# A change to a kernel

A Trainium2 kernel in raw Bass. Each change is traced through the code before it is run; then its result is given, and at the end why.

## The inputs

From the reference program:

~~~python
kernel_name = 'mk_gnn_preln_d4_gnn_r16_9c8155'
~~~

The reference program's inputs, by name, type and shape:

~~~text
x: float32 [3125, 64]
src: int32 [100000]
dst: int32 [100000]
edge_attr_64: float32 [100000, 64]
L0_gnn_W: float32 [8, 64, 64]
L0_gnn_a: float32 [8, 128, 1]
L0_gnn_merge_kernel: float32 [512, 64]
L1_gnn_w1_l: float32 [64, 64]
L1_gnn_b1: float32 [64]
L1_gnn_w1_r: float32 [64, 64]
L1_gnn_w2_l: float32 [64, 64]
L1_gnn_b2: float32 [64]
L1_gnn_w2_r: float32 [64, 64]
L2_gnn_W: float32 [64, 128]
L2_gnn_b: float32 [64]
L3_gnn_W_att: float32 [64, 512]
L3_gnn_att_src: float32 [8, 64]
L3_gnn_att_dst: float32 [8, 64]
L3_gnn_bias_att: float32 [64]
L3_gnn_W1: float32 [64, 128]
L3_gnn_b1: float32 [128]
L3_gnn_W2: float32 [128, 64]
L3_gnn_b2: float32 [64]
L3_gnn_ln1_g: float32 [64]
L3_gnn_ln1_b: float32 [64]
L3_gnn_ln2_g: float32 [64]
L3_gnn_ln2_b: float32 [64]
~~~

## The kernel

This version passes the check below. Parts that the changes do not touch are left out, as marked.

~~~python
import math
from contextlib import ExitStack
import concourse.bass as bass
from concourse import mybir
from concourse.bass import OrderedEngineSet
F32 = mybir.dt.float32
BF16 = mybir.dt.bfloat16
F16 = mybir.dt.float16
I32 = mybir.dt.int32
ALU = mybir.AluOpType
ACT = mybir.ActivationFunctionType
AX = mybir.AxisListType
N, E, F, H = 3125, 100000, 64, 8
P = 125
W = N // P
T = 4
U = 8
G = E // (P * T)
ROWS = 100
EACH = E // ROWS
HALVES = EACH // (P * T)
# ... lines 22 to 24 left out
KV = G + V - 1
# ... lines 26 to 31 left out
WIDE = 112
# ... lines 33 to 38 left out
RING = 12
# ... lines 40 to 42 left out
NW = W * BLK // J
# ... lines 44 to 46 left out
GROUP = 4
# ... lines 48 to 53 left out
WIDEST = 7
PAIR = 2
IN_BANK = 4
# ... lines 57 to 59 left out
PART = 64
NP = -(-TILES // PART)
RING3 = 320
R3 = F + 1 + H
# ... lines 64 to 68 left out
        self.eng, self.sem, self.n = eng, sem, 0
# ... lines 70 to 74 left out
    last = steps // u - 1
# ... lines 76 to 84 left out
    with nc.Fori(1, last, 1, engines=OrderedEngineSet([eng.engine]), hint_back_edge=True) as q:
# ... lines 86 to 89 left out
def over(ap, shape):
    return ap.to_broadcast(list(shape))
# ... lines 92 to 104 left out
class Scope:
# ... lines 106 to 109 left out
    def sb(self, name, shape, dt=F32):
        return self.stack.enter_context(self.nc.sbuf_tensor(f"{self.tag}_{name}", shape, dt))
    def ps(self, name, shape=(128, 512)):
        return self.stack.enter_context(self.nc.psum_tensor(f"{self.tag}_{name}", list(shape), F32))
    def sem(self, name):
        return self.shared.take()
    def sems(self, name, n):
        return [self.sem(f"{name}{i}") for i in range(n)]
    def pool_dma_sems(self, name, n):
        return [self.stack.enter_context(self.nc.semaphore(f"{self.tag}_{name}{i}")) for i in range(n)]
# ... lines 120 to 122 left out
        last = v.tensor_copy(table[32 * i:32 * i + 1, :], windows[32 * i:32 * i + 1, i * each:(i + 1) * each])
# ... lines 124 to 126 left out
        self.nc, self.engine, self.kind, self.words, self.count, self.last = nc, engine, kind, words, count, -1
    def window(self, k):
        assert k == self.last + 1
        self.last = k
# ... lines 131 to 145 left out
def norm_scratch(s):
    s.mean, s.var, s.root = s.sb("mean", [P, W]), s.sb("var", [P, W]), s.sb("root", [P, W])
    s.cen, s.sq = s.sb("cen", [P, W, F]), s.sb("sq", [P, W, F])
    s.var_ready, s.root_ready, s.norms = s.sem("var_ready"), s.sem("root_ready"), 0
def layer_norm(nc, own, s, x, y, relu=True):
    v = nc.vector
    own(v.tensor_reduce(s.mean[:, :], x, AX.X, ALU.add))
    own(v.tensor_scalar(s.mean[:, :], s.mean[:, :], 1.0 / F, None, ALU.mult))
    own(v.tensor_tensor(s.cen[:, :, :], x, over(s.mean[:, :].unsqueeze(2), (P, W, F)), ALU.subtract))
    own(v.tensor_tensor(s.sq[:, :, :], s.cen[:, :, :], s.cen[:, :, :], ALU.mult))
# ... lines 156 to 170 stand in the diff
def set_up(nc, m, io):
    with ExitStack() as stack:
        s = Scope(nc, stack, "setup", m.shared)
        loaded, made, iota_made = s.sem("loaded"), s.sem("made"), s.sem("iota_made")
        ints = s.sb("ints", [P, P], I32)
# ... lines 176 to 216 left out
def order_edges(nc, m):
    with ExitStack() as stack:
        s = Scope(nc, stack, "order", m.shared)
        finish, done = s.sb("finish", [ROWS, HALVES]), s.sb("done", [ROWS, HALVES, KV])
# ... lines 221 to 231 left out
        own_sem, to_pe, from_pe = s.sem("dve_step"), s.sem("operands_ready"), s.sem("sums_ready")
        ps = s.ps("sums")
# ... lines 234 to 236 left out
        def _(dve):
            own = Own(dve, own_sem)
# ... lines 239 to 279 left out
        def _(act):
            for i in range(T):
                act.wait_ge(codes_ready, i + 1)
                nc.scalar.activation(t.src_code[:, i, :], code_ps[i][0:P, 0:KV], ACT.Copy).then_inc(codes_copied, 1)
# ... lines 284 to 306 left out
class Count:
# ... lines 308 to 315 left out
        self.ps = [s.ps(f"count_ps{i}", (128, 2, 512)) for i in range(2)]
# ... lines 317 to 322 left out
    def sp(self, sp):
        nc, m = self.nc, self.m
        def store(q, j, place):
# ... lines 326 to 328 left out
            for lo, hi in ((0, WIDE), (WIDE, P)):
                sp.dma_start(row[lo:hi, :], self.sum[j % DEEP][lo:hi, :, :].rearrange("p a c -> p (a c)")).then_inc(self.sum_out[j % DEEP], 16)
# ... lines 331 to 335 left out
    def values(self, table, k, n, count=UV):
# ... lines 337 to 340 left out
    def dve(self, dve):
        nc, m, v = self.nc, self.m, self.nc.vector
        def add(q, j):
            k, b = UV * q + j, j % 2
            dve.wait_ge(self.count_ready, k + 1)
            if early(q, j, 1):
                v.tensor_copy(self.sum[0][:, :, :], self.ps[0][0:P, :, 0:CW // 2]).then_inc(self.sum_ready, 1)
# ... lines 348 to 366 left out
    def act(self, act):
        nc, m = self.nc, self.m
        def step(q, j):
            k, b = UV * q + j, j % 2
            for t in range(T):
                last = nc.scalar.activation(self.off[b][:, t, :], m.node_iota[:, :], ACT.Abs,
                                            bias=m.fine.src_code[:, t, bass.ds(k, 1)])
            last.then_inc(self.off_ready, 1)
            if not early(q, j, 2):
                act.wait_ge(self.count_ready, k - 1)
            act.wait_ge(self.off_ready, k + 1)
            nc.scalar.activation(self.src_hot[b][:, :, :], self.off[b][:, :, :], ACT.Relu, scale=-1.0,
                                 bias=m.ones[0:P, 0:1]).then_inc(self.src_hot_ready, 1)
        rounds(nc, act, step, None, KV, UV)
# ... lines 381 to 395 left out
class Tables:
    def __init__(self, nc, s, m):
# ... lines 398 to 400 left out
        self.vec, self.h_turned = s.sb("vec", [F, 2 * H]), m.arena[0:F, used:used + N]
        self.score_rows = m.arena[0:H, used + N:used + 3 * N].rearrange("h (a n) -> h a n", a=2)
        self.ps_t = [s.ps(f"turned{i}") for i in range(2)]
        self.ps_v, self.ps_s = s.ps("vec_ps"), s.ps("score_ps")
        self.own_sem = s.sem("dve_step")
        self.h_ready, self.turned, self.copied = s.sem("h_ready"), s.sem("turned"), s.sem("copied")
        self.vec_ready, self.vec_copied = s.sem("vec_ready"), s.sem("vec_copied")
        self.scores_ready, self.rows_ready, self.rows_copied = s.sem("scores_ready"), s.sem("rows_ready"), s.sem("rows_copied")
        self.written = s.sem("written")
        self.chunks = (W + 3) // 4
    def write(self, block, count):
        nc, m, s = self.nc, self.m, self.s
        @block.vector
        def _(dve):
            own = Own(dve, self.own_sem)
            v = nc.vector
            layer_norm(nc, own, s, m.x[:, :, :], m.h[:, :, :])
            v.memset(s.mean[:, 0:1], 0.0).then_inc(self.h_ready, 1)
            dve.wait_ge(self.vec_ready, 1)
            v.tensor_copy(self.vec[:, :], self.ps_v[0:F, 0:2 * H]).then_inc(self.vec_copied, 1)
            dve.wait_ge(self.scores_ready, 1)
# ... lines 422 to 475 left out
def attend(nc, m, tag):
    blocks = [(p, w0, n) for p in range(0, H, PAIR) for w0, n in BLOCKS]
    steps = [(b, w) for b in range(len(blocks)) for w in range(W)]
    with ExitStack() as stack:
        s = Scope(nc, stack, tag, m.shared)
        size, used = WIDEST * P, 0
        z, near, raw, laid = [], [], [], []
# ... lines 483 to 490 left out
        inv = s.sb("inv", [P, PAIR, WIDEST])
# ... lines 492 to 495 left out
        h_ready, laid_out, added, bent, raised = (s.sem(n) for n in ("h_ready", "laid_out", "added", "bent", "raised"))
# ... lines 497 to 508 left out
        def _(sp):
            def load_near(b):
                p, w0, n = blocks[b]
# ... lines 512 to 516 left out
            def load_raw(k):
                b, w = steps[k]
                p, w0, n = blocks[b]
# ... lines 520 to 532 left out
        def _(pool):
# ... lines 534 to 538 left out
            def gather(b):
                p, w0, n = blocks[b]
# ... lines 541 to 559 left out
        def _(dve):
            v = nc.vector
            def add(k):
# ... lines 563 to 567 left out
                rows = near_rows(b)
# ... lines 569 to 573 left out
            def weigh(k):
# ... lines 575 to 577 left out
                for c in range(2):
                    lo, hi = per * c * P, min(per * (c + 1), n) * P
# ... lines 580 to 642 left out
        def _(pe):
# ... lines 644 to 656 left out
            def add_up(k):
# ... lines 658 to 662 left out
                for c in range(-(-n // IN_BANK)):
                    lo, hi = c * IN_BANK * P, min((c + 1) * IN_BANK, n) * P
# ... lines 665 to 680 left out
            pe.wait_ge(h_ready, 1)
# ... lines 682 to 692 left out
        self.chunks = [(w, min(AT_ONCE, W - w)) for w in range(0, W, AT_ONCE)]
# ... lines 694 to 703 left out
        self.sb = [arena[:, i, :, :] for i in range(HELD)]
# ... lines 705 to 710 left out
        for lo, hi in ((0, WIDE), (WIDE, P)):
# ... lines 712 to 714 left out
def count_sum(nc, m, tag, turn_no, with_tiles=False):
    held = m.held
    order = range(held.first[turn_no], held.first[turn_no] + held.per)
    chunks = [held.chunks[held.order[x]] for x in order]
    with ExitStack() as stack:
# ... lines 720 to 722 left out
        ps = [s.ps(f"ps{i}") for i in range(2)]
        turned_ps = [s.ps(f"turned_ps{i}") for i in range(2)]
        h_ready, sums_ready, sums_copied, turned, done = (
            s.sem(n) for n in ("h_ready", "sums_ready", "sums_copied", "turned", "done"))
# ... lines 727 to 742 left out
        def _(dve):
            nc.vector.memset(h_one[:, :, F:F + 1], 1.0)
            nc.vector.tensor_copy(h_one[:, :, 0:F], m.h[:, :, :]).then_inc(h_ready, 1)
            for c, (w, n) in enumerate(chunks):
# ... lines 747 to 752 left out
                dve.wait_ge(turned, c + 1)
                nc.vector.tensor_copy(m.acc[:, w:w + n, 0:F + 1], turned_ps[c % 2][0:P, 0:n * (F + 1)].rearrange(
                    "p (w f) -> p w f", f=F + 1)).then_inc(done, 1)
        @block.scalar
        def _(act):
            for c, (w, n) in enumerate(chunks):
                act.wait_ge(sums_ready, c + 1)
                if c >= 2:
                    act.wait_ge(turned, c - 1)
                nc.scalar.activation(sums[c % 2][:, 0:n * P], ps[c % 2][0:F + 1, 0:n * P], ACT.Copy).then_inc(sums_copied, 1)
        @block.tensor
        def _(pe):
            def turn(c):
                w, n = chunks[c]
                pe.wait_ge(sums_copied, c + 1)
                if c >= 2:
                    pe.wait_ge(done, c - 1)
# ... lines 770 to 772 left out
                last.then_inc(turned, 1)
            pe.wait_ge(h_ready, 1)
# ... lines 775 to 792 left out
class Tiles:
# ... lines 794 to 797 left out
        self.bounds, self.last = s.sb("bounds", [TILE, W - 1]), s.sb("last_of_tile", [TILE, TB])
        self.flags, self.finish = s.sb("flags", [TILE, TB, W - 1]), s.sb("finish", [TILE, TB])
        self.index_i, self.index = s.sb("index_i", [TILE, TB], I32), s.sb("index", [TILE, TB])
        self.done = [s.sb(f"done{b}", [TILE, KT]) for b in range(TB)]
        self.tile_f, self.window_f = s.sb("tile_f", [TILE, KT]), s.sb("window_f", [TILE, KT])
        self.src_ps = s.ps("src_ps", (128, 2, 512))
        self.ps = s.ps("tiles_ps", (128, 2, 512))
# ... lines 805 to 808 left out
    def gpsimd(self, pool):
        g = self.nc.gpsimd
        g.memset(self.src_i[:, :, :], 0).then_inc(self.cleared, 1)
        g.memset(self.dst_i[:, :, :], -1).then_inc(self.cleared, 1)
        g.iota(self.index_i[:, :], pattern=[[TILE, TB]], base=0, channel_multiplier=1).then_inc(self.cleared, 1)
# ... lines 814 to 826 left out
        own = Own(dve, self.step)
        self.own = own
# ... lines 829 to 856 left out
        v, m, own = self.nc.vector, self.m, self.own
# ... lines 858 to 877 left out
    def relate(self, dve):
# ... lines 879 to 882 left out
        self.own(v.scalar_tensor_tensor(rel, window, -float(P), self.ps[:, :, 0:KT // 2], ALU.mult, ALU.add))
def tile_sum(nc, m, tag, edge_attr):
    rounds_n, batches = -(-STEPS2 // U), (TILES + U - 1) // U
    with ExitStack() as stack:
        s = Scope(nc, stack, tag, m.shared)
        rows = s.sb("rows", [TILE, RING, U, F])
        attr = s.sb("attr", [TILE, RING, U, F])
        hot = [s.sb(f"hot{i}", [TILE, U, P]) for i in range(4)]
        sum_ps = [s.ps(f"sum_ps{i}") for i in range(4)]
        hot_ready, msg_ready, sums_ready, acc_ready, zeroed = (
            s.sem(n) for n in ("hot_ready", "msg_ready", "sums_ready", "acc_ready", "zeroed"))
# ... lines 894 to 899 stand in the diff
        def steps_of(r):
            return range(U * r, min(U * r + U, STEPS2))
        def finished(b):
            return b - RING + 4
        @block.sync
        def _(sp):
            for b in range(batches):
                if b == RING:
                    windows3.load(sp)
                if b == 4 * RING:
                    windows3.fill(sp)
# ... lines 911 to 913 left out
                whole = n if b + 1 < batches else n - 1
                first = b * U * TILE
                sp.dma_start(attr[:, b % RING, 0:whole, :], edge_attr[first:first + whole * TILE, :].rearrange(
                    "(t e) f -> e t f", e=TILE)).then_inc(attr_in[b % RING], 16)
                if whole < n:
# ... lines 919 to 927 stand in the diff
                    k = U * b + t
                    pool.indirect_dma_start(rows[:, b % RING, t, :], None, m.hidden_rows[:, :],
                                            bass.IndirectOffsetOnAxis(ap=m.tile_src[:, k:k + 1], axis=0)
                                            ).then_inc(rows_in[b % RING], 16)
        @block.vector
        def _(dve):
            v, unpack = nc.vector, Unpack(nc, nc.vector, mybir.EngineType.DVE, m.tile_words, W)
            def one_hot(r):
                if r >= 4:
                    dve.wait_ge(sums_ready, r - 3)
                v.tensor_tensor(hot[r % 4][:, :, :], over(m.tile_rel[:, U * r:U * r + U].unsqueeze(2), (TILE, U, P)),
                                over(m.node_row[:, :].unsqueeze(1), (TILE, U, P)), ALU.is_equal).then_inc(hot_ready, 1)
            def messages(b):
                dve.wait_ge(rows_in[b % RING], m.rows_base[b % RING] + 16 * U * (b // RING) + 16 * tiles_of(b))
                dve.wait_ge(attr_in[b % RING], 16 * (b // RING + 1) + (16 if b + 1 == batches else 0))
                v.tensor_tensor(rows[:, b % RING, :, :], rows[:, b % RING, :, :], attr[:, b % RING, :, :],
                                ALU.mult).then_inc(msg_ready, 1)
            def accumulate(r):
                dve.wait_ge(sums_ready, r + 1)
                for k in steps_of(r):
                    window = unpack.window(k)
                    if k:
                        dve.wait_ge(acc_ready, k)
                    here, j = m.acc[:, bass.ds(window, 1), 0:F], k - U * r
                    v.tensor_tensor(here, here, sum_ps[r % 4][0:P, j * F:(j + 1) * F].unsqueeze(1),
                                    ALU.add).then_inc(acc_ready, 1)
# ... lines 954 to 959 stand in the diff
                if r == 20:
                    windows3.select(dve)
                if r == 24:
                    windows3.relate(dve)
                if r + 1 < rounds_n:
                    one_hot(r + 1)
                if r + 1 < batches:
                    messages(r + 1)
                accumulate(r)
# ... lines 969 to 974 stand in the diff
                if r == 21:
                    windows3.pick_keys(pe)
                pe.wait_ge(hot_ready, r + 1)
                if r < batches:
# ... lines 979 to 981 left out
                flat = rows[:, :, :, :].rearrange("p b t f -> p (b t) f")
                for k in steps_of(r):
                    j, place = k - U * r, unpack.place(k, unpack.window(k), U * RING)
                    last = nc.tensor.matmul(sum_ps[r % 4][0:P, j * F:(j + 1) * F], hot[r % 4][:, j, :],
                                            flat[:, bass.ds(place, 1), :].rearrange("p a f -> p (a f)"),
# ... lines 987 to 990 left out
class Dense:
    def __init__(self, nc, s, m, ps_t, ps_o, tag):
        self.nc, self.m, self.ps_t, self.ps_o = nc, m, ps_t, ps_o
        self.turned_sb = s.sb(f"{tag}_sb", [128, W * P])
        self.ready, self.turned = s.sem(f"{tag}_in_ready"), s.sem(f"{tag}_turned")
        self.copied, self.out_ready = s.sem(f"{tag}_copied"), s.sem(f"{tag}_out")
        self.chunks = (W + 3) // 4
    def pe_turn(self, pe, cat, width):
        pe.wait_ge(self.ready, 1)
        for c in range(self.chunks):
            if c >= 2:
                pe.wait_ge(self.copied, c - 1)
            for w in range(4 * c, min(4 * c + 4, W)):
                o = (w % 4) * P
                last = self.nc.tensor.transpose(self.ps_t[c % 2][0:width, o:o + P], cat[:, w, 0:width], self.m.ident[0:P, 0:P])
            last.then_inc(self.turned, 1)
    def pe_out(self, pe, width, weight):
        pe.wait_ge(self.copied, self.chunks)
        for w in range(W):
            last = self.nc.tensor.matmul(self.ps_o[w // 8][0:P, (w % 8) * F:(w % 8 + 1) * F],
                                         self.turned_sb[0:width, w * P:(w + 1) * P], weight, start=True, stop=True)
        last.then_inc(self.out_ready, 1)
    def act(self, act, width):
        for c in range(self.chunks):
            act.wait_ge(self.turned, c + 1)
            n = P * (min(4 * c + 4, W) - 4 * c)
            self.nc.scalar.activation(self.turned_sb[0:width, 4 * c * P:4 * c * P + n], self.ps_t[c % 2][0:width, 0:n],
                                      ACT.Copy).then_inc(self.copied, 1)
    def banks(self):
        for b in range(4):
            n = min(8, W - 8 * b)
            yield 8 * b, n, self.ps_o[b][0:P, 0:n * F].rearrange("p (w f) -> p w f", f=F)
def finish_layer0(nc, m):
    with ExitStack() as stack:
        s = Scope(nc, stack, "l0end", m.shared)
        norm_scratch(s)
        own_sem = s.sem("dve_step")
        block = stack.enter_context(nc.Block())
        @block.vector
        def _(dve):
            own, v = Own(dve, own_sem), nc.vector
            own(v.scalar_tensor_tensor(m.gathered[:, :, :], m.gathered[:, :, :], 0.2, m.gathered[:, :, :], ALU.mult, ALU.max))
            own(v.tensor_tensor(m.x[:, :, :], m.x[:, :, :], m.gathered[:, :, :], ALU.add))
            layer_norm(nc, own, s, m.x[:, :, :], m.h[:, :, :])
        @block.scalar
        def _(act):
            norm_root(nc, act, s, 1)
        @block.sync
        def _(sp):
            for x in range(EARLY):
                m.held.load(sp, x)
def finish_mean(nc, m, tag, weight, bias, kind):
    with ExitStack() as stack:
# ... lines 1044 to 1092 stand in the diff
    own(v.tensor_copy(out, out_i))
    own(v.scalar_tensor_tensor(rest, out, -float(n), x, ALU.mult, ALU.add))
    own(v.scalar_tensor_tensor(out, rest, float(n), out, ALU.is_ge, ALU.add))
    own(v.scalar_tensor_tensor(out, rest, 0.0, out, ALU.is_ge, ALU.add))
    own(v.tensor_scalar(out, out, -1.0, None, ALU.add))
class Windows3:
# ... lines 1099 to 1105 left out
        self.bounds, self.last = s.sb("w3_bounds", [TILE, NW - 1]), s.sb("w3_last", [TILE, TB])
        self.flags, self.finish = s.sb("w3_flags", [TILE, TB, NW - 1]), s.sb("w3_finish", [TILE, TB])
        self.done = s.sb("w3_done", [TILE, TB, KJ])
# ... lines 1109 to 1117 left out
        self.ps, self.small = s.ps("w3_ps", (128, 2, 512)), s.ps("w3_small")
# ... lines 1119 to 1123 left out
    def gpsimd(self, pool):
        g = self.nc.gpsimd
        g.memset(self.dst_i[:, :, :], -1).then_inc(self.cleared, 1)
        g.memset(self.m.first_tile[:, :], 0).then_inc(self.cleared, 1)
        g.iota(self.index_i[:, :], pattern=[[TILE, TB]], base=0, channel_multiplier=1).then_inc(self.cleared, 1)
        g.iota(self.step_i[:, :], pattern=[[1, KJ]], base=0, channel_multiplier=0).then_inc(self.cleared, 1)
        g.iota(self.node_i[:, :], pattern=[[P, W]], base=0, channel_multiplier=1).then_inc(self.cleared, 1)
# ... lines 1131 to 1146 left out
    def fill(self, sp):
# ... lines 1148 to 1153 left out
        sp.dma_start(m.table3[N:N + BLK - P, :], self.zero[:, :]).then_inc(self.filled, 16)
# ... lines 1155 to 1162 left out
        own = Own(dve, self.step)
        self.own = own
# ... lines 1165 to 1204 left out
        v, m, own = self.nc.vector, self.m, self.own
# ... lines 1206 to 1221 left out
        before, inside = self.small[0:P, 64:64 + W], self.small[0:P, 128:128 + W]
# ... lines 1223 to 1239 left out
    def pick_keys(self, pe):
        nc = self.nc
        pe.wait_ge(self.to_pe, 2)
        for c in range(2):
            for b in range(TB):
                n = self.used(b)
                last = nc.tensor.matmul(self.ps[:, c, 0:KJ // 2], self.key[0:n, b, :],
                                        self.done[0:n, b, c * (KJ // 2):(c + 1) * (KJ // 2)],
                                        start=(b == 0), stop=(b == TB - 1))
        last.then_inc(self.from_pe, 1)
    def relate(self, dve):
        v = self.nc.vector
        dve.wait_ge(self.from_pe, 2)
        rel, window = (x.rearrange("p (c k) -> p c k", c=2) for x in (self.m.rel3[:, :], self.window_f[:, :]))
        self.own(v.scalar_tensor_tensor(rel, window, -float(J), self.ps[:, :, 0:KJ // 2], ALU.mult, ALU.add))
# ... lines 1255 to 1314 stand in the diff
                nc.scalar.activation(h_turned[:, 4 * c * P:4 * c * P + n], ps_t[c % 2][0:F, 0:n], ACT.Copy).then_inc(copied, 1)
# ... lines 1316 to 1337 stand in the diff
    groups = -(-STEPS3 // STEPS)
    with ExitStack() as stack:
        s = Scope(nc, stack, "l3", m.shared)
        rows = s.sb("rows", [TILE, RING3, R3])
        att = s.sb("att", [TILE, RING3, H])
# ... lines 1343 to 1347 left out
        of_values = m.values3[:, :, :].rearrange("p w c -> p (w c)")
# ... lines 1349 to 1351 left out
        near = spare[0:PART, :].rearrange("p (h e) -> p h e", h=H)
# ... lines 1353 to 1366 left out
        own_sem = s.sem("dve_step")
# ... lines 1368 to 1387 left out
        def _(sp):
# ... lines 1389 to 1407 left out
            sp.wait_ge(m.scattered, 16 * W)
# ... lines 1409 to 1422 left out
        def _(pool):
            nc.gpsimd.memset(key_i[2][:, :], -1).then_inc(keys_blank, 1)
            def tile_firsts(p, landed):
                n = part_tiles(p)
                pool.indirect_dma_start(tile_first[0:n, p, :], None, m.node_values[:, :],
                                        bass.IndirectOffsetOnAxis(ap=m.first_tile[0:n, p:p + 1], axis=0)).then_inc(landed, 16)
# ... lines 1429 to 1444 left out
        def _(dve):
            own, v = Own(dve, own_sem), nc.vector
            unpack = Unpack(nc, nc.vector, mybir.EngineType.DVE, m.words3, NW)
            def score(p):
# ... lines 1449 to 1481 left out
                v.tensor_copy(pack[N_, 3, :], over(key[N_, TILE - 1:TILE], (n, H))).then_inc(packed, 1)
            def join(p):
# ... lines 1484 to 1499 left out
                v.tensor_tensor(change[:, :], change[:, :], ends[:, 0:1], ALU.subtract).then_inc(change_ready, 1)
                own(v.tensor_copy(last_keys[:, 0:1], last_keys[:, n:n + 1]))
            def settle(p):
# ... lines 1503 to 1521 left out
                v.tensor_tensor(z[N_, :, :], z[N_, :, :], top[N_, :, :], ALU.subtract).then_inc(z_ready, 1)
            def build(g):
# ... lines 1524 to 1526 left out
                if o == 0:
                    ahead = min(HERE, KJ - STEPS * g)
                    v.tensor_tensor(here[:, 0:ahead, :], over(m.rel3[:, STEPS * g:STEPS * g + ahead].unsqueeze(2), (TILE, ahead, J)),
                                    over(m.window_iota[:, :].unsqueeze(1), (TILE, ahead, J)), ALU.is_equal).then_inc(here_ready, 1)
                    dve.wait_ge(here_ready, STEPS * g // HERE + 1)
                dve.wait_ge(step_ready, g + 1)
                v.tensor_tensor(hot[g % 3][:, 0:n, :, :], over(here[:, o:o + n, :].unsqueeze(2), (TILE, n, H, J)),
                                over(step_att[:, g % AHEAD, 0:n, :].unsqueeze(3), (TILE, n, H, J)), ALU.mult).then_inc(hot_ready, 1)
# ... lines 1535 to 1550 left out
            v.tensor_copy(select[:, :, :], over(m.ident[0:H, 0:H].unsqueeze(2), (H, H, J))).then_inc(select_ready, 1)
# ... lines 1552 to 1668 left out
def finish_layer3(nc, m, io, out):
    with ExitStack() as stack:
# ... lines 1671 to 1675 left out
        inv, less = s.sb("inv", [TILE, NW]), s.sb("less", [TILE, NW])
# ... lines 1677 to 1687 left out
        hidden = s.sb("hidden", [2 * F, W * P])
# ... lines 1689 to 1692 left out
        own_sem, blank, turned = s.sem("dve_step"), s.sem("blank"), s.sem("heads_turned")
# ... lines 1694 to 1700 left out
        ff_out, result_ready, written = s.sem("ff_out"), s.sem("result_ready"), s.sem("written")
        block = stack.enter_context(nc.Block())
        bias_att, b2, g1, c1, g2, c2 = (vectors[:, i * F:(i + 1) * F] for i in range(6))
        chunks = (W + 3) // 4
# ... lines 1705 to 1709 left out
        def _(dve):
            own, v = Own(dve, own_sem), nc.vector
            def divide(w):
                o = w * per
                here = m.acc[:, o:o + per, 0:F]
                v.tensor_tensor(here, here, over(inv[:, o:o + per].unsqueeze(2), (TILE, per, F)), ALU.mult).then_inc(acc_ready, 1)
            def by_head(ap, half):
                return ap.rearrange("f (b h a j) -> f b h a j", h=H // 2, a=2, j=J)[:, :, :, half, :]
            def add_back(g):
                w0, n = GROUP * g, len(blocks_of(g))
# ... lines 1720 to 1726 left out
            v.tensor_tensor(less[:, :], inv[:, :], m.loop3[:, :], ALU.mult).then_inc(less_ready, 1)
# ... lines 1728 to 1733 left out
            for w in range(W):
# ... lines 1735 to 1746 left out
                dve.wait_ge(turned, w + 1)
# ... lines 1748 to 1760 left out
            v.tensor_tensor(x1[:, :, :], x1[:, :, :], rowwise(c1), ALU.add).then_inc(dense1.ready, 1)
            dve.wait_ge(dense1.ready, 1)
# ... lines 1763 to 1772 left out
        def _(pool):
            nc.gpsimd.memset(own_turned[:, N:N + BLK - P], 0.0).then_inc(blank, 1)
        @block.tensor
        def _(pe):
            def turn(w):
# ... lines 1778 to 1783 left out
                last.then_inc(turned, 1)
# ... lines 1785 to 1822 left out
            pe.wait_ge(dense1.copied, chunks)
# ... lines 1824 to 1830 left out
            pe.wait_ge(ff_ready, chunks)
# ... lines 1832 to 1836 left out
        def _(act):
            act.wait_ge(less_out, 1)
            nc.scalar.activation(less_turned[:, :, :], ps_h[0][0:NW // 2, 0:2 * TILE].rearrange("w (a c) -> w a c", a=2),
                                 ACT.Copy).then_inc(less_copied, 1)
            for g in range(groups):
# ... lines 1842 to 1845 left out
                nc.scalar.activation(heads_sb[g % 2][:, 0:n], ps_h[g % 2][0:F, 0:n], ACT.Copy).then_inc(heads_copied, 1)
# ... lines 1847 to 1849 left out
            for c in range(chunks):
                act.wait_ge(ff_psum, c + 1)
                n = P * (min(4 * c + 4, W) - 4 * c)
                nc.scalar.activation(hidden[:, 4 * c * P:4 * c * P + n], ps_h[c % 2][:, 0:n], ACT.Relu,
                                     bias=ff1_b[:, 0:1]).then_inc(ff_ready, 1)
            norm_root(nc, act, s, 2)
        @block.sync
        def _(sp):
            sp.dma_start(h[:, :, :], m.table3[0:N, :].rearrange("(w p) c -> p w c", p=P)[:, :, 0:F]).then_inc(base_in, 16)
            sp.dma_start(vectors[:, :], io["rows"][3:9, :].rearrange("a n -> (a n)").partition_broadcast(P)).then_inc(base_in, 16)
            sp.dma_start(own_turned[:, 0:N], m.turned3[:, :]).then_inc(own_in, 16)
# ... lines 1861 to 1877 left out
            sp.dma_start(out.rearrange("(w p) f -> p w f", p=P), x1[:, :, :]).then_inc(written, 16)
            sp.wait_ge(written, 16)
class Memory:
    pass
def program(nc, io, out):
    m = Memory()
    with ExitStack() as stack:
        def sb(name, shape, dt=F32):
            return stack.enter_context(nc.sbuf_tensor(name, shape, dt))
        def ints(name, shape):
            return sb(name, shape, I32)
        m.ident, m.ones, m.upto = (sb(n, [128, 128]) for n in ("ident", "ones", "upto"))
# ... lines 1890 to 1893 left out
        m.first_edge, m.first_tile = ints("first_edge", [P, W]), ints("first_tile", [PART, NP])
        m.found_index, m.values3 = ints("found_index", [NW // 2, 2, J]), sb("values3", [P, W, 2 * H])
# ... lines 1896 to 1898 left out
        m.scattered = stack.enter_context(nc.semaphore("scattered"))
# ... lines 1900 to 1903 left out
        m.score_rows, m.table3 = dram("score_rows", (2, H, N)), dram("table3", (N + BLK - P, R3))
        m.x_rows, m.turned3, m.weights3 = dram("x_rows", (N, F)), dram("turned3", (F, N)), dram("weights3", (NW, TILE))
        m.hidden_rows, m.node_values = dram("hidden_rows", (N, F)), dram("node_values", (N, 2 * H))
        m.node_loop, m.found_rows = dram("node_loop", (W * BLK, H)), dram("found_rows", (W * BLK,), I32)
        m.firsts, m.reference = dram("firsts", (E_PAD + N, 2 * H)), dram("reference", (E_PAD + 1, H))
        m.shared = SharedSems(nc, stack, 48)
        with ExitStack() as first:
            def first_sb(name, shape, dt=F32):
                return first.enter_context(nc.sbuf_tensor(name, shape, dt))
            m.x, m.h = first_sb("x", [P, W, F]), first_sb("h", [P, W, F])
            m.wt3, m.at3 = first_sb("wt3", [F, HF]), first_sb("at3", [F, 2 * H])
            m.sage1, m.sage2, m.edge_w = (first_sb(n, [2 * F, F]) for n in ("sage1", "sage2", "edge_w"))
            m.rows = first_sb("rows", [P, 3 * F])
# ... lines 1917 to 1922 stand in the diff
                m.arena = held.enter_context(nc.sbuf_tensor("arena", [128, HELD * AT_ONCE * V // W * CW], F32))
                m.held = Counts(nc, held, m)
                with ExitStack() as layer0:
                    def layer0_sb(name, shape, dt=F32):
                        return layer0.enter_context(nc.sbuf_tensor(name, shape, dt))
# ... lines 1928 to 1931 left out
                    with ExitStack() as early:
                        def early_sb(name, shape, dt=F32):
                            return early.enter_context(nc.sbuf_tensor(name, shape, dt))
# ... lines 1935 to 1955 left out
        m.acc = stack.enter_context(nc.sbuf_tensor("acc3", [TILE, NW, F + 1], F32))
        attend3(nc, m)
        finish_layer3(nc, m, io, out)
def kernel(**inputs):
# ... lines 1960 to 1963 left out
    a0, w0 = a["L0_gnn_a"], a["L0_gnn_W"]
# ... lines 1965 to 1990 left out
~~~

## The check

Each version is built for the chip and then run in the instruction-level simulator with its race detector on. The run must end, and the outputs must be finite and agree with the reference within bounds. A version can fail by a data race, a semaphore race, a deadlock, NaN or inf, wrong values, a read of memory that it has not written, or a refusal by the build. The simulator fills memory that was never written with NaN and refuses most reads of bytes that still belong to an earlier tile. The race detector takes semaphore waits and drains, with what follows from them, as order. Queue order serves between TensorE's matmuls and transposes, except in the row-tile case below; on another engine it does not order a compute instruction's write after an earlier compute instruction's read, whatever the distance. It also counts as data races, when nothing orders them, two engines on one PSUM bank and 32-partition quadrant, reads included; two matmuls from different row tiles of one tiling mode into one bank and quadrant; and two Pool instructions in which different Q7 cores both read or both write the same 16 partitions, the cores being counted from each operand's start partition. A wait on an engine's compute instruction covers its earlier compute instructions. Most reads of SBUF or PSUM bytes last written under another tensor's name are refused, padding included.

## Change 1, to the kernel above

~~~diff
--- before.py
+++ after.py
@@ -156,15 +156,18 @@
     own(v.tensor_reduce(s.var[:, :], s.sq[:, :, :], AX.X, ALU.add))
     v.tensor_scalar(s.var[:, :], s.var[:, :], 1.0 / F, 1e-5, ALU.mult, ALU.add).then_inc(s.var_ready, 1)
     s.norms += 1
+    norm_factor(nc, own, s)
+    own(v.tensor_tensor(y, s.cen[:, :, :], over(s.var[:, :].unsqueeze(2), (P, W, F)), ALU.mult))
+    if relu:
+        own(v.tensor_scalar(y, y, 0.0, None, ALU.max))
+def norm_factor(nc, own, s):
+    v = nc.vector
     own.eng.wait_ge(s.root_ready, s.norms)
     own(v.reciprocal(s.root[:, :], s.root[:, :]))
     own(v.tensor_tensor(s.mean[:, :], s.root[:, :], s.root[:, :], ALU.mult))
     own(v.tensor_tensor(s.var[:, :], s.var[:, :], s.mean[:, :], ALU.mult))
     own(v.tensor_scalar(s.var[:, :], s.var[:, :], -0.5, 1.5, ALU.mult, ALU.add))
     own(v.tensor_tensor(s.var[:, :], s.var[:, :], s.root[:, :], ALU.mult))
-    own(v.tensor_tensor(y, s.cen[:, :, :], over(s.var[:, :].unsqueeze(2), (P, W, F)), ALU.mult))
-    if relu:
-        own(v.tensor_scalar(y, y, 0.0, None, ALU.max))
 def norm_root(nc, act, s, n):
     act.wait_ge(s.var_ready, n)
     nc.scalar.activation(s.root[:, :], s.var[:, :], ACT.Sqrt).then_inc(s.root_ready, 1)
@@ -894,6 +897,7 @@
         attr_in = s.sems("attr_in", RING)
         rows_in = m.rows_in
         windows3 = Windows3(nc, s, m)
+        vec_ps, vec_ready = s.ps("vec_ps"), s.sem("vec_ready")
         block = stack.enter_context(nc.Block())
         def tiles_of(b):
             return min(U, TILES - U * b)
@@ -919,9 +923,11 @@
                     sp.dma_start(attr[0:LAST, b % RING, whole, :], edge_attr[E - LAST:E, :]).then_inc(attr_in[b % RING], 16)
         @block.gpsimd
         def _(pool):
-            nc.gpsimd.memset(m.acc[:, :, 0:F], 0.0).then_inc(zeroed, 1)
-            windows3.gpsimd(pool)
             for b in range(batches):
+                if b == 1:
+                    nc.gpsimd.memset(m.acc[:, :, 0:F], 0.0).then_inc(zeroed, 1)
+                if b == 2:
+                    windows3.gpsimd(pool)
                 if b >= RING:
                     pool.wait_ge(sums_ready, finished(b))
                 for t in range(tiles_of(b)):
@@ -954,6 +960,8 @@
             one_hot(0)
             messages(0)
             dve.wait_ge(zeroed, 1)
+            dve.wait_ge(vec_ready, 1)
+            v.tensor_copy(m.vec3[:, :], vec_ps[0:F, 0:2 * H])
             for r in range(rounds_n):
                 if r == 16:
                     windows3.find_finish(dve)
@@ -969,6 +977,12 @@
         @block.tensor
         def _(pe):
             unpack = Unpack(nc, nc.tensor, mybir.EngineType.PE, m.tile_words, W)
+            for a in range(2):
+                for h in range(H):
+                    c = a * H + h
+                    last = nc.tensor.matmul(vec_ps[0:F, c:c + 1], m.wt3[:, h * F:(h + 1) * F], m.at3[:, c:c + 1],
+                                            start=True, stop=True)
+            last.then_inc(vec_ready, 1)
             for r in range(rounds_n):
                 if r == 17:
                     windows3.count_finished(pe)
@@ -1044,49 +1058,102 @@
         s = Scope(nc, stack, tag, m.shared)
         norm_scratch(s)
         cat = s.sb("cat", [P, W, 2 * F])
+        turned_sb = s.sb("turned_sb", [2 * F, W * P])
         inv = s.sb("inv", [P, W])
         ps_t = [s.ps(f"ps_t{i}") for i in range(2)]
         ps_o = [s.ps(f"ps_o{i}") for i in range(4)]
-        dense = Dense(nc, s, m, ps_t, ps_o, "dense")
-        own_sem, rows_ready, written = s.sem("dve_step"), s.sem("rows_ready"), s.sem("written")
+        own_sem, means_in, h_in = s.sem("dve_step"), s.sem("means_in"), s.sem("h_in")
+        turned, copied, out_ready = s.sem("turned"), s.sem("copied"), s.sem("out_ready")
+        cen_ready, sq_ready, h_out, written = s.sem("cen_ready"), s.sem("sq_ready"), s.sem("h_out"), s.sem("written")
         block = stack.enter_context(nc.Block())
+        normed = kind != "hidden"
+        banks = [(w, min(8, W - w)) for w in range(0, W, 8)]
+        chunks = (W + 3) // 4
         @block.vector
         def _(dve):
             own, v = Own(dve, own_sem), nc.vector
+            def variance(i):
+                w, n = banks[i]
+                dve.wait_ge(sq_ready, i + 1)
+                own(v.tensor_reduce(s.var[:, w:w + n], s.sq[:, w:w + n, :], AX.X, ALU.add))
             if kind == "hidden":
                 own(v.tensor_copy(m.degree[:, :], m.acc[:, :, F]))
             own(v.tensor_scalar(inv[:, :], m.degree[:, :], 1.0, None, ALU.max))
             own(v.reciprocal(inv[:, :], inv[:, :]))
-            own(v.tensor_tensor(cat[:, :, 0:F], m.acc[:, :, 0:F], over(inv[:, :].unsqueeze(2), (P, W, F)), ALU.mult))
-            v.tensor_copy(cat[:, :, F:2 * F], m.h[:, :, :]).then_inc(dense.ready, 1)
-            dve.wait_ge(dense.out_ready, 1)
-            for w0, n, out in dense.banks():
-                b = over(bias.unsqueeze(1), (P, n, F))
-                if kind == "hidden":
-                    own(v.tensor_tensor(m.h[:, w0:w0 + n, :], out, b, ALU.add))
+            for w, n in banks:
+                v.tensor_tensor(cat[:, w:w + n, 0:F], m.acc[:, w:w + n, 0:F], over(inv[:, w:w + n].unsqueeze(2), (P, n, F)),
+                                ALU.mult).then_inc(means_in, 1)
+            if normed:
+                own(v.tensor_tensor(m.x[:, :, :], m.x[:, :, :], over(bias.unsqueeze(1), (P, W, F)), ALU.add))
+            for i, (w, n) in enumerate(banks):
+                dve.wait_ge(out_ready, i + 1)
+                out = ps_o[i][0:P, 0:n * F].rearrange("p (w f) -> p w f", f=F)
+                if normed:
+                    x, cen, mean = m.x[:, w:w + n, :], s.cen[:, w:w + n, :], s.mean[:, w:w + n]
+                    own(v.tensor_tensor(x, x, out, ALU.add))
+                    own(v.tensor_reduce(mean, x, AX.X, ALU.add))
+                    own(v.tensor_scalar(mean, mean, 1.0 / F, None, ALU.mult))
+                    v.tensor_tensor(cen, x, over(mean.unsqueeze(2), (P, n, F)), ALU.subtract).then_inc(cen_ready, 1)
+                    if i:
+                        variance(i - 1)
                 else:
-                    own(v.tensor_tensor(cat[:, w0:w0 + n, 0:F], out, b, ALU.add))
-                    own(v.tensor_tensor(m.x[:, w0:w0 + n, :], m.x[:, w0:w0 + n, :], cat[:, w0:w0 + n, 0:F], ALU.add))
-            if kind == "hidden":
-                own(v.tensor_scalar(m.h[:, :, :], m.h[:, :, :], 0.0, None, ALU.max))
-            if kind == "last":
-                layer_norm(nc, own, s, m.x[:, :, :], m.h[:, :, :])
-            v.memset(inv[:, :], 0.0).then_inc(rows_ready, 1)
+                    own(v.tensor_tensor(m.h[:, w:w + n, :], out, over(bias.unsqueeze(1), (P, n, F)), ALU.add))
+                    own(v.tensor_scalar(m.h[:, w:w + n, :], m.h[:, w:w + n, :], 0.0, None, ALU.max))
+            if normed:
+                variance(len(banks) - 1)
+                v.tensor_scalar(s.var[:, :], s.var[:, :], 1.0 / F, 1e-5, ALU.mult, ALU.add).then_inc(s.var_ready, 1)
+                norm_factor(nc, own, s)
+                for w, n in banks:
+                    h = m.h[:, w:w + n, :]
+                    own(v.tensor_tensor(h, s.cen[:, w:w + n, :], over(s.var[:, w:w + n].unsqueeze(2), (P, n, F)), ALU.mult))
+                    v.tensor_scalar(h, h, 0.0, None, ALU.max).then_inc(h_out, 1)
         @block.tensor
         def _(pe):
-            dense.pe_turn(pe, cat, 2 * F)
-            dense.pe_out(pe, 2 * F, weight)
+            for c in range(chunks + 2):
+                if c >= 2:
+                    pe.wait_ge(copied, c - 1)
+                if c < chunks:
+                    pe.wait_ge(means_in, c // 2 + 1)
+                    pe.wait_ge(h_in, c // 2 + 1)
+                    for w in range(4 * c, min(4 * c + 4, W)):
+                        o = (w % 4) * P
+                        last = nc.tensor.transpose(ps_t[c % 2][0:2 * F, o:o + P], cat[:, w, :], m.ident[0:P, 0:P])
+                    last.then_inc(turned, 1)
+                if c >= 2:
+                    done = min(4 * (c - 2) + 4, W)
+                    for w in range(4 * (c - 2), done):
+                        last = nc.tensor.matmul(ps_o[w // 8][0:P, (w % 8) * F:(w % 8 + 1) * F],
+                                                turned_sb[:, w * P:(w + 1) * P], weight, start=True, stop=True)
+                    if done % 8 == 0 or done == W:
+                        last.then_inc(out_ready, 1)
         @block.scalar
         def _(act):
-            dense.act(act, 2 * F)
-            if kind == "last":
+            def square(i):
+                w, n = banks[i]
+                act.wait_ge(cen_ready, i + 1)
+                nc.scalar.activation(s.sq[:, w:w + n, :], s.cen[:, w:w + n, :], ACT.Square).then_inc(sq_ready, 1)
+            for w, n in banks:
+                nc.scalar.activation(cat[:, w:w + n, F:2 * F], m.h[:, w:w + n, :], ACT.Copy).then_inc(h_in, 1)
+            for c in range(chunks):
+                act.wait_ge(turned, c + 1)
+                n = P * (min(4 * c + 4, W) - 4 * c)
+                nc.scalar.activation(turned_sb[:, 4 * c * P:4 * c * P + n], ps_t[c % 2][0:2 * F, 0:n],
+                                     ACT.Copy).then_inc(copied, 1)
+                if normed and c >= 5:
+                    square(c - 5)
+            if normed:
+                for i in range(chunks - 5, len(banks)):
+                    square(i)
                 norm_root(nc, act, s, 1)
         if kind == "last":
             @block.sync
             def _(sp):
-                sp.wait_ge(rows_ready, 1)
-                sp.dma_start(m.hidden_rows[:, :].rearrange("(w p) c -> p w c", p=P), m.h[:, :, :]).then_inc(written, 16)
-                sp.wait_ge(written, 16)
+                stored = m.hidden_rows[:, :].rearrange("(w p) c -> p w c", p=P)
+                for i, (w, n) in enumerate(banks):
+                    sp.wait_ge(h_out, i + 1)
+                    for lo, hi in ((0, WIDE), (WIDE, P)):
+                        sp.dma_start(stored[lo:hi, w:w + n, :], m.h[lo:hi, w:w + n, :]).then_inc(written, 16)
+                sp.wait_ge(written, 32 * len(banks))
 def floor_div(v, own, out, out_i, x, rest, n):
     own(v.tensor_scalar(out, x, 1.0 / n, None, ALU.mult))
     own(v.tensor_copy(out_i, out))
@@ -1255,60 +1322,50 @@
 def tables3(nc, m):
     with ExitStack() as stack:
         s = Scope(nc, stack, "l3tab", m.shared)
-        norm_scratch(s)
         h_turned = s.sb("h_turned", [F, N])
-        vec = s.sb("vec", [F, 2 * H])
         rows = s.sb("rows", [P, W, R3])
         loop = s.sb("loop", [BLK, W, H])
         ps_t = [s.ps(f"turned{i}") for i in range(2)]
-        ps_v, ps_s = s.ps("vec_ps"), s.ps("score_ps")
-        own_sem, h_ready, turned, copied = s.sem("dve_step"), s.sem("h_ready"), s.sem("turned"), s.sem("copied")
-        vec_ready, vec_copied, scores_ready = s.sem("vec_ready"), s.sem("vec_copied"), s.sem("scores_ready")
+        ps_s = [s.ps(f"score_ps{i}") for i in range(4)]
+        own_sem, turned, copied, scores_ready = s.sem("dve_step"), s.sem("turned"), s.sem("copied"), s.sem("scores_ready")
         rows_ready, values_ready, written = s.sem("rows_ready"), s.sem("values_ready"), s.sem("written")
         block = stack.enter_context(nc.Block())
+        banks = [(w, min(8, W - w)) for w in range(0, W, 8)]
         chunks = (W + 3) // 4
         @block.vector
         def _(dve):
             own, v = Own(dve, own_sem), nc.vector
-            layer_norm(nc, own, s, m.x[:, :, :], m.h[:, :, :])
-            v.tensor_copy(rows[:, :, 0:F], m.h[:, :, :]).then_inc(h_ready, 1)
+            own(v.tensor_copy(rows[:, :, 0:F], m.h[:, :, :]))
             own(v.memset(rows[:, :, F:F + 1], 1.0))
             own(v.memset(loop[:, :, :], 0.0))
-            dve.wait_ge(vec_ready, 1)
-            v.tensor_copy(vec[:, :], ps_v[0:F, 0:2 * H]).then_inc(vec_copied, 1)
-            dve.wait_ge(scores_ready, 1)
-            both = ps_s[0:P, 0:W * 2 * H].rearrange("p (w a h) -> p w a h", a=2, h=H)
-            near, own_loop = m.values3[:, :, 0:H], m.values3[:, :, H:2 * H]
-            v.tensor_copy(rows[:, :, F + 1:R3], both[:, :, 0, :]).then_inc(rows_ready, 1)
-            own(v.tensor_copy(near, both[:, :, 1, :]))
-            own(v.tensor_tensor(own_loop, near, both[:, :, 0, :], ALU.add))
-            own(v.scalar_tensor_tensor(own_loop, own_loop, 0.2, own_loop, ALU.mult, ALU.max))
-            v.tensor_copy(loop[0:P, :, :], own_loop).then_inc(values_ready, 1)
+            for i, (w, n) in enumerate(banks):
+                dve.wait_ge(scores_ready, i + 1)
+                both = ps_s[i][0:P, 0:n * 2 * H].rearrange("p (w a h) -> p w a h", a=2, h=H)
+                near, own_loop = m.values3[:, w:w + n, 0:H], m.values3[:, w:w + n, H:2 * H]
+                v.tensor_copy(rows[:, w:w + n, F + 1:R3], both[:, :, 0, :]).then_inc(rows_ready, 1)
+                own(v.tensor_copy(near, both[:, :, 1, :]))
+                own(v.tensor_tensor(own_loop, near, both[:, :, 0, :], ALU.add))
+                own(v.scalar_tensor_tensor(own_loop, own_loop, 0.2, own_loop, ALU.mult, ALU.max))
+                v.tensor_copy(loop[0:P, w:w + n, :], own_loop).then_inc(values_ready, 1)
         @block.tensor
         def _(pe):
-            for a in range(2):
-                for h in range(H):
-                    c = a * H + h
-                    last = nc.tensor.matmul(ps_v[0:F, c:c + 1], m.wt3[:, h * F:(h + 1) * F], m.at3[:, c:c + 1],
-                                            start=True, stop=True)
-            last.then_inc(vec_ready, 1)
-            pe.wait_ge(h_ready, 1)
-            for c in range(chunks):
+            for c in range(chunks + 2):
                 if c >= 2:
                     pe.wait_ge(copied, c - 1)
-                for w in range(4 * c, min(4 * c + 4, W)):
-                    o = (w % 4) * P
-                    last = nc.tensor.transpose(ps_t[c % 2][0:F, o:o + P], m.h[:, w, :], m.ident[0:P, 0:P])
-                last.then_inc(turned, 1)
-            pe.wait_ge(vec_copied, 1)
-            pe.wait_ge(copied, chunks)
-            for w in range(W):
-                last = nc.tensor.matmul(ps_s[0:P, w * 2 * H:(w + 1) * 2 * H], h_turned[:, w * P:(w + 1) * P], vec[:, :],
-                                        start=True, stop=True)
-            last.then_inc(scores_ready, 1)
+                if c < chunks:
+                    for w in range(4 * c, min(4 * c + 4, W)):
+                        o = (w % 4) * P
+                        last = nc.tensor.transpose(ps_t[c % 2][0:F, o:o + P], m.h[:, w, :], m.ident[0:P, 0:P])
+                    last.then_inc(turned, 1)
+                if c >= 2:
+                    done = min(4 * (c - 2) + 4, W)
+                    for w in range(4 * (c - 2), done):
+                        last = nc.tensor.matmul(ps_s[w // 8][0:P, (w % 8) * 2 * H:(w % 8 + 1) * 2 * H],
+                                                h_turned[:, w * P:(w + 1) * P], m.vec3[:, :], start=True, stop=True)
+                    if done % 8 == 0 or done == W:
+                        last.then_inc(scores_ready, 1)
         @block.scalar
         def _(act):
-            norm_root(nc, act, s, 1)
             for c in range(chunks):
                 act.wait_ge(turned, c + 1)
                 n = P * (min(4 * c + 4, W) - 4 * c)
@@ -1316,22 +1373,25 @@
         @block.sync
         def _(sp):
             sp.dma_start(m.x_rows.rearrange("(w p) f -> p w f", p=P), m.x[:, :, :]).then_inc(written, 16)
-            sp.wait_ge(rows_ready, 1)
-            for lo, hi in ((0, WIDE), (WIDE, P)):
-                sp.dma_start(m.table3[0:N, :].rearrange("(w p) c -> p w c", p=P)[lo:hi, :, :], rows[lo:hi, :, :]).then_inc(written, 16)
-            sp.wait_ge(values_ready, 1)
+            table = m.table3[0:N, :].rearrange("(w p) c -> p w c", p=P)
+            for i, (w, n) in enumerate(banks):
+                sp.wait_ge(rows_ready, i + 1)
+                for lo, hi in ((0, WIDE), (WIDE, P)):
+                    sp.dma_start(table[lo:hi, w:w + n, :], rows[lo:hi, w:w + n, :]).then_inc(written, 16)
+            sp.wait_ge(values_ready, len(banks))
             for lo, hi in ((0, WIDE), (WIDE, P)):
                 sp.dma_start(m.node_values[:, :].rearrange("(w p) c -> p w c", p=P)[lo:hi, :, :], m.values3[lo:hi, :, :]).then_inc(written, 16)
             sp.dma_start(m.node_loop[:, :].rearrange("(w p) h -> p w h", p=BLK), loop[:, :, :]).then_inc(written, 16)
             sp.wait_ge(copied, chunks)
             sp.dma_start(m.turned3[:, :], h_turned[:, :]).then_inc(written, 16)
-            sp.wait_ge(written, 112)
+            sp.wait_ge(written, 16 * (5 + 2 * len(banks)))
         @block.gpsimd
         def _(pool):
-            pool.wait_ge(values_ready, 1)
-            for w in range(W):
-                pool.indirect_dma_start(m.firsts[:, :], bass.IndirectOffsetOnAxis(ap=m.first_edge[:, w:w + 1], axis=0),
-                                        m.values3[:, w, :], None).then_inc(m.scattered, 16)
+            for i, (lo, n) in enumerate(banks):
+                pool.wait_ge(values_ready, i + 1)
+                for w in range(lo, lo + n):
+                    pool.indirect_dma_start(m.firsts[:, :], bass.IndirectOffsetOnAxis(ap=m.first_edge[:, w:w + 1], axis=0),
+                                            m.values3[:, w, :], None).then_inc(m.scattered, 16)
 def part_tiles(p):
     return min(PART, TILES - PART * p)
 def attend3(nc, m):
@@ -1917,6 +1977,7 @@
             m.tile_iota, m.node_row, m.step_iota = (first_sb(n, [TILE, k]) for n, k in (
                 ("tile_iota", KT), ("node_row", P), ("step_iota", KV)))
             m.sums = first_sb("sums", [P, W, F + 1])
+            m.vec3 = first_sb("vec3", [F, 2 * H])
             m.tile_rel = first.enter_context(nc.sbuf_tensor("tile_rel", [TILE, KT], F32))
             m.tile_words = first.enter_context(nc.sbuf_tensor("tile_words", [97, KT // 4], I32))
             with ExitStack() as held:
~~~

### Trace

1. Hunks in the diff's order.
- `layer_norm`: its tail is split into `norm_factor`; touches `s.root`, `s.mean`, `s.var`, `root_ready`, `s.norms`.
- `tile_sum` scope: adds the PSUM tensor `vec_ps` and the semaphore `vec_ready`.
- `tile_sum` Pool: the `m.acc` memset moves to `b == 1`, `windows3.gpsimd` to `b == 2`.
- `tile_sum` DVE: a wait and a copy of `vec_ps` into `m.vec3`.
- `tile_sum` PE: 16 one-column matmuls into `vec_ps`.
- `finish_mean`: `Dense` is replaced by a banked pipeline with new semaphores `means_in`, `h_in`, `turned`, `copied`, `out_ready`, `cen_ready`, `sq_ready`, `h_out`; the norm is written out by bank.
- `tables3`: the norm and vec matmuls go; scores are split over four PSUM tensors; stores and scatters go by bank.
- `program`: `m.vec3`, 64 bytes per partition.

2. `layer_norm` itself. `s.norms += 1` stays in it, just ahead of `norm_factor(nc, own, s)`. A first call waits `root_ready >= 1`, which `norm_root(nc, act, s, 1)` supplies. The order of operations is unchanged, so `finish_layer0` behaves as before.

3. PSUM in `tile_sum`: `sum_ps` 4 tensors of 2 KiB, `windows3.ps` two banks, `small` one, `vec_ps` one. That makes 8, exactly the 8 banks that the Trainium skill gives per partition. In `tables3` the count is 2 + 4 = 6; in `finish_mean` 2 + 4 = 6, as before.

4. Pool move in `tile_sum`. Could DVE wait for ever on `zeroed`? Pool's first wait comes at `b >= RING`, that is b = 12, and the memset is issued at b = 1, so `zeroed` reaches 1 without any DVE progress. `windows3.gpsimd` at b = 2 is likewise ahead of every Pool wait shown in that loop. The SP use, `windows3.load(sp)`, comes at b = 12; the waits inside it are left out.

5. `vec3`. PE issues the 16 matmuls before any wait; operands are wt3 [64, 64] and at3 [64, 1], output `vec_ps[0:64, c]`. Each has `start=True` and its own column, so nothing accumulates. DVE waits `vec_ready` 1, then copies, with no increment of its own. Is the PE read in `tables3` ordered after that copy? Later DVE `one_hot(r + 1)` increments `hot_ready`, which PE waits on with `pe.wait_ge(hot_ready, r + 1)`; a wait on an engine's compute instruction covers its earlier compute instructions. That closes it. The load of `wt3` and `at3` is in lines left out.

6. `finish_mean`, PE loop. W = 25, so chunks = 7 and banks are (0,8), (8,8), (16,8), (24,1).
- c = 0: waits `means_in` 1, `h_in` 1, turns w 0..3 into `ps_t[0]`.
- c = 2: waits `copied` 1, which frees `ps_t[0]` and fills `turned_sb` chunk 0; then multiplies chunk 0, done = 4, no increment.
- c = 3: done = 8, `out_ready` 1. c = 5: 16, value 2. c = 7: 24, value 3. c = 8: waits `copied` 7, done = 25, value 4.

DVE reads `ps_o[i]` after `out_ready` i + 1, when PE has left that bank. These waits close both PSUM hazards.

7. `finish_mean`, ACT. Four copies of `m.h` into `cat` give `h_in` 4. For c = 5, `square(0)` waits `cen_ready` 1, which needs `out_ready` 1, and that needs only `copied` 2. For c = 6, `square(1)` waits `cen_ready` 2, which needs `copied` 4. Then `range(2, 4)` gives squares 2 and 3, needing `copied` 6 and 7, both already issued. DVE's `variance(i - 1)` comes after the bank's `cen` increment, so no cycle forms. The writes of `m.h` in the hidden case follow `out_ready`, which follows PE's wait on `h_in` for the same bank, so that write-after-read is ordered.

8. `finish_mean`, the norm, for `normed` kinds (`kind == "last"` at least). DVE issues
`v.tensor_scalar(s.var[:, :], ... ).then_inc(s.var_ready, 1)` and then `norm_factor(nc, own, s)`. ACT issues `norm_root(nc, act, s, 1)`: waits `var_ready` 1, writes `s.root` from `s.var`, increments `root_ready`.
The first instruction that `norm_factor` issues is `own.eng.wait_ge(s.root_ready, s.norms)`. What is `s.norms` here? `norm_scratch(s)` sets `s.norms = 0` on this fresh Scope. The only increment printed is inside `layer_norm`, which this version of `finish_mean` no longer calls. No line of the new branch has `s.norms += 1`. The wait is therefore `root_ready >= 0`, true at once.

9. Consequence. DVE goes straight on to `v.reciprocal(s.root[:, :], s.root[:, :])`, reading and writing `s.root`, while ACT's Sqrt writes the same [125, 25] bytes. Does anything else order the two? The last DVE wait on ACT before it, `root_ready >= 0` apart, is `sq_ready` 4, issued by ACT ahead of `norm_root`; nothing after Sqrt is waited on by DVE. ACT waits only for the variance, not for the reciprocal. So the Sqrt write and the reciprocal are unordered. The Trainium skill states that engines run in parallel and synchronize only through semaphores.
A second pair follows: `own(v.tensor_tensor(s.var, s.var, s.mean, ALU.mult))` writes `s.var` while Sqrt may still read it; again no wait stands between.

10. The same spot as a read of unset data. On a likely schedule the reciprocal starts before Sqrt has finished, and `s.root` under this scope's name has no earlier writer. The bytes would then be NaN or an earlier tensor's, refused as a stale read. That depends on timing; the missing order does not.

11. Rest of `finish_mean`. `h_out` reaches 4; SP issues 2 stores per bank, 8 x 16 = 128 = `32 * len(banks)`. The in-place relu follows an owned multiply, and `m.h` is stored after its increment. This closes.

12. `tables3`. PE follows the same c = 0..8 pattern; `scores_ready` reaches 4. DVE reads `ps_s[i]` of n * 16 columns, at most 128, after PE has left it. Stores: x_rows 1, table 8, node_values 2, node_loop 1, turned3 1, thus 13 = 5 + 8, matching `16 * (5 + 2 * len(banks))`. Scatters run 8 + 8 + 8 + 1 = 25, matching `sp.wait_ge(m.scattered, 16 * W)`.

13. Weighing. Pipelines, banks and counts close. The zero wait of step 8 leaves DVE's reciprocal and ACT's Sqrt unordered on `s.root`, with a second unordered pair on `s.var`. This holds on every schedule, whereas the stale or NaN read at the same instruction rests on timing and could be reported instead. The forecast is a data race in the first normed `finish_mean`, with a stale read of `s.root` as the nearest alternative.

Verdict before the run: it fails with a data race (chance of passing: 3 in 100).

### Result

The version read memory that it had not written, or went out of bounds.

~~~text
RuntimeError: Attempt to read data for sbuf tensor l1b_end_root (id: 124) accessed memory that's potentially conflicting with
  - l1b_h_one (line 111, 
~~~

## Trying a fix

Steps 8 to 10 found this fault. The message's `l1b_end_root` is `s.root` of a normed `finish_mean`, read by the reciprocal after the wait for `root_ready >= 0`; `l1b_h_one` is the earlier tensor on those bytes, and the text is cut after its line 111. The wait must count one norm.

~~~diff
--- before.py
+++ after.py
@@ -1103,4 +1103,5 @@
                 variance(len(banks) - 1)
                 v.tensor_scalar(s.var[:, :], s.var[:, :], 1.0 / F, 1e-5, ALU.mult, ALU.add).then_inc(s.var_ready, 1)
+                s.norms += 1
                 norm_factor(nc, own, s)
                 for w, n in banks:
~~~

With `s.norms` at 1, the reciprocal waits for ACT's Sqrt, which also orders the later write of `s.var` after the Sqrt's read. `norm_root(nc, act, s, 1)` supplies exactly one increment, and ACT reaches it without needing the norm's result, so no deadlock is added. No count or space total changes. The first fault stopped the run early, so the later stores of `finish_mean`, the changed `tile_sum` and the banked `tables3` are untested; they are part of the remaining risk. Chance of passing: 77 in 100.

The patched version passed the check.

The run confirms that the added `s.norms += 1` closes the fault in `finish_mean`, and that the later stores and the banked `tables3` hold in the simulator; the patched version was not run on a chip. The patch cures the fault with only the order needed, and gives up neither an overlap nor a part of the change. Each caller of `norm_factor` must still count its own norm; both printed callers now do.

## Why change 1 failed

A wait for at least 0 orders nothing; a wait that is to order the reader of a buffer after its writer has to ask for a count that cannot be met before the writer has finished. In the kernel before the change, `s.norms += 1` stood just ahead of the wait, both inside `layer_norm`, so every wait shown had its increment.

A chip would be harmed: the Trainium skill's architecture overview says engines run in parallel and synchronize only through semaphores, so the reciprocal could take stale bytes.

The trace in hindsight. The cause in steps 8 and 9 is right, and step 10 describes the read that was reported; the ranking in step 13 is not right. Step 13 put the race first because the missing order holds on every schedule, but that does not settle which of the two checks speaks first. The printed code pointed the other way: the reciprocal follows the `var_ready` tensor_scalar on DVE with no wait for the Sqrt between them, while Sqrt must first see `var_ready` on ACT. The read thus tends to come before Sqrt's write, the only write of `s.root` in this scope ahead of the reciprocal's own, and the check states that most reads of bytes last written under another tensor's name are refused.

The pass agrees with the counts of steps 11 and 12 (128, 13 stores, 25 scatters), which recount correctly.

To carry over. When a wait that compares with a Python counter is split into a helper with a new caller, check that the counter's increment reaches that caller too. If the freed instruction reads a buffer whose only earlier writer in that scope was the one waited for, the unwritten or stale read may be reported in place of the race.
